# A change to a kernel

A Trainium2 kernel in raw Bass. Each change is traced through the code before it is run; then its result is given, and at the end why.

## The inputs

The reference program's inputs, by name, type and shape:

~~~text
L0_attn_x: float32 [8, 256, 128]
L0_attn_W_Q: float32 [128, 128]
L0_attn_W_K: float32 [128, 128]
L0_attn_W_V: float32 [128, 128]
L0_attn_W_O: float32 [128, 128]
L0_ffn_shared_gate: float32 [256, 128]
L0_ffn_shared_up: float32 [256, 128]
L0_ffn_shared_down: float32 [128, 256]
L0_ffn_gate_w: float32 [8, 128, 256]
L0_ffn_up_w: float32 [8, 128, 256]
L0_ffn_down_w: float32 [8, 256, 128]
L0_ffn_router_w: float32 [8, 128]
L0_ffn_routing_bias: float32 [8]
~~~

## The kernel

This version passes the check below. Parts that the changes do not touch are left out, as marked.

~~~python
import concourse.bass as bass
from concourse import mybir
from contextlib import ExitStack
def attention_moe_kernel(nc, x, w_proj, w_gu, w_dn, r_bias, rope, pick, shapes, out, xs, ys):
    fp32 = mybir.dt.float32
    fr = mybir.dt.float32r
    i32 = mybir.dt.int32
    ALU = mybir.AluOpType
    ACT = mybir.ActivationFunctionType
    AX = mybir.AxisListType
    TOK, D = x.shape
    NE = 8
    NX = NE + 1
    BLK = 512
    NB = TOK // BLK
    T = TOK // 128
    TB = BLK // 128
    SEQ = 256
    HEADS, HD = 16, 8
    SCALE = HD ** -0.5
    EPS = 1e-5
    PV, PO, PR = 512, 640, 768
    WP = w_proj.shape[1]
    TERMS = 3 * HD
    TERMS_MAX = TERMS + 2
    NT = 40
    BATCHES = [0, 4, 4, 2]
    assert sum(BATCHES) * 4 == NT and NT * 128 == xs.shape[0]
    PER = BATCHES[1]
    with ExitStack() as ctx:
        def sb(name, shape, dt=fp32):
            return ctx.enter_context(nc.sbuf_tensor(name, shape, dt))
        def sem(name):
            return ctx.enter_context(nc.semaphore(name))
# ... lines 35 to 39 left out
        gu_h = sb("gu_h", [128, NX * 512], fr)
        gu_l = sb("gu_l", [128, NX * 512], fr)
        dn = sb("dn", [128, NX * 2 * 128])
        sel = sb("sel", [128, 16, 128], fr)
        rope_t = sb("rope_t", [128, 2, BLK])
# ... lines 45 to 54 left out
        sg = sb("sg", [128, 2, 512])
        hid = sb("hid", [128, 2, 512])
        t1 = sb("t1", [128, BLK])
        t2 = sb("t2", [128, BLK])
        vh = sb("vh", [128, 2, BLK], fr)
        vl = sb("vl", [128, 2, BLK], fr)
        cx = sb("cx", [128, 4, BLK])
        cn = sb("cn", [128, TB, 128])
        ch = sb("ch", [128, BLK], fr)
        cl = sb("cl", [128, BLK], fr)
        rc = sb("rc", [128, TB, 16])
        tile_buf = sb("tile_buf", [128, 2048])
        xth = sb("xth", [128, 2, 512], fr)
        xtl = sb("xtl", [128, 2, 512], fr)
# ... lines 69 to 81 left out
        xs_t = tile_buf[:, 0:1024].rearrange("p (a j d) -> p a j d", a=2, j=4)
# ... lines 83 to 86 left out
        yb = spare[:, 0:1024].rearrange("p (a n) -> p a n", a=2)
        rt = spare[:, 1024:1536].rearrange("p (a n) -> p a n", a=4)
        small = spare[:, 1536:1664].rearrange("p (a n) -> p a n", a=8)
        st = spare[:, 1664:1760].rearrange("p (t k) -> p t k", t=T)
        mv = spare[:, 1760:1792].rearrange("p (t k) -> p t k", t=T)
        rbias = spare[:, 1792:1800]
        fin = cn.rearrange("p t n -> p (t n)")
        ident, tri, kone = cst[:, 0:128], cst[:, 128:256], cst[:, 256:257]
        steps, ramp = cst[:, 257:273], cst[0:1, 273:273 + NT]
        sc = ctx.enter_context(nc.psum_tensor("sc", [128, 4, 512], fp32))
        gu_p = ctx.enter_context(nc.psum_tensor("gu_p", [128, 2, 512], fp32))
        acc = ctx.enter_context(nc.psum_tensor("acc", [128, 512], fp32))
        misc = ctx.enter_context(nc.psum_tensor("misc", [128, 512], fp32))
        def sems(names):
            return [sem(n) for n in names.split()]
# ... lines 102 to 108 left out
        rt_ok, lg_ok, en_ok, mask_ok, cnt_ok, pos_ok, te_ok, sent = sems("rt_ok lg_ok en_ok mask_ok cnt_ok pos_ok te_ok sent")
        v_ok, vall_ok = sems("v_ok vall_ok")
        proj_ok, rope_ok, qk_ok, vh_ok, vl_ok = sems("proj_ok rope_ok qk_ok vh_ok vl_ok")
        pick_ok, qst_ok, kst_ok, vaug_ok = sems("pick_ok qst_ok kst_ok vaug_ok")
        a_ok, mx_ok, mt_ok, nmh_ok, nml_ok, mrow_ok = sems("a_ok mx_ok mt_ok nmh_ok nml_ok mrow_ok")
        b_ok, ex_ok, pv_ok, cx_ok, ct_ok, rc_ok, cn_ok = sems("b_ok ex_ok pv_ok cx_ok ct_ok rc_ok cn_ok")
        cnt2_ok, ch_ok, cl_ok, f_ok, ft_ok, o_ok, st_out = sems("cnt2_ok ch_ok cl_ok f_ok ft_ok o_ok st_out")
        g_ok, u_ok, silu_ok, h_ok, down_ok = sems("g_ok u_ok silu_ok h_ok down_ok")
        tx_ok, txh_ok, txl_ok, tg_ok, ts_ok, th_ok = sems("tx_ok txh_ok txl_ok tg_ok ts_ok th_ok")
        tht_ok, tt_ok, tdn_ok, ty_ok, y_st = sems("tht_ok tt_ok tdn_ok ty_ok y_st")
        got = [sem(f"got{n}") for n in range(NB)]
        sum_ok = sem("sum_ok")
        x_v = x.rearrange("(t p) d -> p t d", p=128)
        out_v = out.rearrange("(t p) d -> p t d", p=128)
        xs_v = xs.rearrange("(i p) d -> p i d", p=128)
        ys_v = ys.rearrange("(i p) d -> p i d", p=128)
        def tok(n):
            return bass.ds(n * BLK, BLK)
        def after(eng, sem_, count):
            if not isinstance(count, int) or count > 0:
                eng.wait_ge(sem_, count)
        def bank_of(w, hb):
            return (4 * w + hb) % 4
        def tiles(n):
            return 4 * BATCHES[n] if isinstance(n, int) else 4 * PER
        def batch0(n):
            return sum(BATCHES[:n]) if isinstance(n, int) else (n - 1) * PER
        block = ctx.enter_context(nc.Block())
        @block.sync
        def _(sp):
            for j in range(4):
                sp.dma_start(xr[:, 4 * j:4 * j + 4, :], x_v[:, 4 * j:4 * j + 4, :]).then_inc(ld_x[j], 16)
                if j == 0:
                    sp.dma_start(cst[:, :], shapes).then_inc(ld_c, 16)
            sp.dma_start(rbias[:, :], r_bias.rearrange("(a e) -> a e", a=1).to_broadcast([128, NE])).then_inc(ld_rb, 16)
            sp.dma_start(rope_t[:, :, :], rope).then_inc(ld_rope, 16)
            sp.wait_ge(zero_ok, 1)
            sp.dma_start(xs_v, mx[:, :].rearrange("p (a d) -> p a d", a=1).to_broadcast([128, NT, 128])).then_inc(xs0, 16)
            sp.dma_start(dn[:, :], w_dn).then_inc(ld_dn, 16)
            def load_rows(q, b):
                sp.dma_start(xs_t[:, b % 2, :, :], xs_v[:, bass.ds(q * 4, 4), :]).then_inc(ld_xs[b % 2], 16)
            def store_rows(q, b):
                sp.wait_ge(ty_ok, q + 1)
                sp.dma_start(ys_v[:, bass.ds(q * 4, 4), :], yb[:, b % 2, :].rearrange("p (j d) -> p j d", j=4)).then_inc(y_st, 16)
            def body(it, last):
                for b in range(tiles(it) // 4):
                    if b >= 2:
                        sp.wait_ge(tx_ok, batch0(it) + b - 1)
                        load_rows(batch0(it) + b, b)
                    if b >= 1:
                        store_rows(batch0(it) + b - 1, b - 1)
                if tiles(it):
                    b = tiles(it) // 4 - 1
                    store_rows(batch0(it) + b, b)
                sp.wait_ge(nml_ok, it + 1)
                sp.wait_ge(nmh_ok, it + 1)
                sp.dma_start(qst.bitcast(fp32)[TERMS:TERMS + 97:32, :, :], nmh.bitcast(fp32)[:, :]).then_inc(mrow_ok, 16)
                sp.dma_start(qst.bitcast(fp32)[TERMS + 1:TERMS + 98:32, :, :], nml.bitcast(fp32)[:, :]).then_inc(mrow_ok, 16)
                if not last:
                    if isinstance(it, int):
                        sp.wait_ge(sent, 16 * 2 * T)
                    else:
                        sp.wait_ge(y_st, it * 16 * PER)
                    for b in range(2):
                        load_rows(batch0(it + 1) + b, b)
            body(0, False)
            with sp.Fori(1, NB - 1) as it:
                body(it, False)
            body(NB - 1, True)
            for n in range(NB):
                sp.wait_ge(sum_ok, n + 1)
                sp.dma_start(out_v[:, n * TB:n * TB + TB, :], xr[:, n * TB:n * TB + TB, :]).then_inc(st_out, 16)
            sp.wait_ge(st_out, 16 * NB)
        @block.gpsimd
        def _(pool):
            def rope_sum(n, w):
                pool.wait_ge(rope_ok, n * 2 + w + 1)
                pool.tensor_tensor(t1[:, :], t1[:, :], t2[:, :], ALU.add).then_inc(qk_ok, 1)
            def low_part(n, w):
                pool.wait_ge(vh_ok, n * 2 + w + 1)
                pool.tensor_tensor(vl[:, w, :], t1[:, :], vh.bitcast(fp32)[:, w, :], ALU.subtract).then_inc(vl_ok, 1)
            def values(n):
                after(pool, pv_ok, n * 4)
                pool.tensor_copy(v_aug[:, :, :, 0:HD], v_all[:, bass.ds(n * TB, TB), :].rearrange("p t (h d) -> p t h d", d=HD)).then_inc(vaug_ok, 1)
            pool.memset(mx[:, :], 0.0).then_inc(zero_ok, 1)
            pool.memset(one[:, :], 1.0).then_inc(one_ok, 1)
            pool.memset(v_aug[:, :, :, :], 1.0).then_inc(vone_ok, 1)
            pool.wait_ge(wph_ok, 1)
            pool.tensor_tensor(wp_l[:, :], wp_raw, wp_h.bitcast(fp32)[:, :], ALU.subtract).then_inc(wpl_ok, 1)
            for e in range(NX):
                pool.wait_ge(guh_ok, e + 1)
                cols = slice(512 * e, 512 * e + 512)
                pool.tensor_tensor(gu_l[:, cols], gu_raw[:, cols], gu_h.bitcast(fp32)[:, cols], ALU.subtract).then_inc(gul_ok, 1)
                if e in (4, 6):
                    rope_sum(0, e // 2 - 2)
                    low_part(0, e // 2 - 2)
            pool.wait_ge(vone_ok, 1)
            pool.wait_ge(vall_ok, 4)
            values(0)
            pool.wait_ge(xs0, 16)
            pool.wait_ge(pos_ok, 1)
            def send(t):
                for s in range(2):
                    pool.indirect_dma_start(out=xs, out_offset=bass.IndirectOffsetOnAxis(ap=pos[:, s, t:t + 1], axis=0),
                                            in_=xn[:, t, :], in_offset=None).then_inc(sent, 16)
            def body(it, last):
                if not last:
                    rope_sum(it + 1, 0)
                    low_part(it + 1, 0)
                    rope_sum(it + 1, 1)
                    low_part(it + 1, 1)
                    values(it + 1)
            for t in range(10):
                send(t)
            body(0, False)
            for t in range(10, T):
                send(t)
            with pool.Fori(1, NB - 1) as it:
                body(it, False)
            pool.wait_ge(y_st, 16 * NT // 4)
            for t in range(T):
                for s in range(2):
                    pool.indirect_dma_start(out=y_got[:, s, t, :], out_offset=None, in_=ys,
                                            in_offset=bass.IndirectOffsetOnAxis(ap=pos[:, s, t:t + 1], axis=0)).then_inc(got[t // TB], 16)
        @block.scalar
        def _(act):
# ... lines 235 to 245 left out
            def gate_up_high(e):
                act.wait_ge(ld_gu[e // 3], 16)
                cols = slice(512 * e, 512 * e + 512)
                act.activation(gu_h[:, cols], gu_raw[:, cols], ACT.Copy).then_inc(guh_ok, 1)
# ... lines 250 to 255 left out
                gate_up_high(e)
            def high_part(n, w):
                act.wait_ge(qk_ok, n * 2 + w + 1)
                act.activation(vh[:, w, :], t1[:, :], ACT.Copy).then_inc(vh_ok, 1)
            def k_rows(n, hb):
                act.wait_ge(pick_ok, n * 8 + 4 + hb + 1)
                act.activation(kst[:, hb, :], sc[:, bank_of(1, hb), :], ACT.Identity, bias=kone).then_inc(kst_ok, 1)
# ... lines 263 to 276 left out
            def tile_high(it, b):
                q = batch0(it) + b
                act.wait_ge(tx_ok, q + 1)
                if b >= 2:
                    act.wait_ge(tg_ok, (q - 1) * 4)
                act.activation(xth[:, b % 2, :], acc[:, :], ACT.Copy).then_inc(txh_ok, 1)
            def tile_silu(it, s):
                i = batch0(it) * 4 + s
                act.wait_ge(tg_ok, i + 1)
                if s >= 2:
                    act.wait_ge(th_ok, i - 1)
                act.activation(sg_t[:, s % 2, :], gu_p[:, s % 2, 0:256], ACT.Silu).then_inc(ts_ok, 1)
            def tile_hidden_t(it, s):
                i = batch0(it) * 4 + s
                act.wait_ge(tht_ok, i + 1)
                if s >= 2:
                    act.wait_ge(tdn_ok, i - 1)
                act.activation(htb[:, s % 2, :], acc[:, 0:256], ACT.Copy).then_inc(tt_ok, 1)
            def tile_out(it, b):
                q = batch0(it) + b
                act.wait_ge(tdn_ok, q * 4 + 4)
                if b >= 2:
                    act.wait_ge(y_st, (q - 1) * 16)
                else:
                    act.wait_ge(ct_ok, it * 4)
                act.activation(yb[:, b % 2, :], misc[:, :], ACT.Copy).then_inc(ty_ok, 1)
            def silu(it, u):
                act.wait_ge(g_ok, it * 2 + u + 1)
                act.activation(sg[:, u, :], gu_p[:, 0, :], ACT.Silu).then_inc(silu_ok, 1)
            def body(it, last):
                n = tiles(it)
                if n:
                    tile_high(it, 0)
                for s in range(n + 2 if n else 0):
                    if s < n:
                        tile_silu(it, s)
                    if 1 <= s <= n:
                        tile_hidden_t(it, s - 1)
                    if s % 4 == 1 and s >= 5:
                        tile_out(it, (s - 5) // 4)
                    if s % 4 == 2 and s // 4 + 1 < n // 4:
                        tile_high(it, s // 4 + 1)
                act.wait_ge(mt_ok, it + 1)
                after(act, mrow_ok, it * 32)
                act.activation(nmh[:, :], sc[0:64, 0, 0:128], ACT.Copy, scale=-1.0).then_inc(nmh_ok, 1)
                for p in range(16):
                    hb, g = p // 4, p % 4
                    act.wait_ge(b_ok, it * 16 + p + 1)
                    after(act, pv_ok, it * 4 + max(hb - 1, 0))
                    act.activation(pt[:, hb % 2, g, :, :], sc[:, 2 * (p % 2):2 * (p % 2) + 2, :], ACT.Exp, scale=SCALE).then_inc(ex_ok, 1)
                silu(it, 0)
                silu(it, 1)
                act.wait_ge(cnt2_ok, it + 1)
                act.activation(ch[:, :], misc[:, :], ACT.Copy).then_inc(ch_ok, 1)
                if not last:
                    for hb in range(4):
                        k_rows(it + 1, hb)
                act.wait_ge(down_ok, it * 2 + 2)
                act.activation(fin, acc[:, :], ACT.Copy).then_inc(f_ok, 1)
            body(0, False)
            with act.Fori(1, NB - 1) as it:
# ... lines 338 to 340 left out
        def _(dve):
            chain = [0]
            def link(ins):
                chain[0] += 1
                ins.then_inc(dve_chain, 1)
                dve.wait_ge(dve_chain, chain[0])
# ... lines 347 to 362 left out
            for j in range(4):
                dve.wait_ge(xh_ok, j + 1)
                dve.tensor_tensor(xl[:, tok(j)], sc[:, j, :], xh.bitcast(fp32)[:, tok(j)], ALU.subtract).then_inc(xl_ok, 1)
            def rotate(n, w):
                dve.wait_ge(proj_ok, n * 2 + w + 1)
                after(dve, vl_ok, n * 2 + w)
                dve.tensor_tensor(t1[:, :], gu_p[:, 0, :], rope_t[:, 0, :], ALU.mult)
                dve.tensor_tensor(t2[:, :], gu_p[:, 1, :], rope_t[:, 1, :], ALU.mult).then_inc(rope_ok, 1)
            def high_part(n, w):
                dve.wait_ge(qk_ok, n * 2 + w + 1)
                dve.wait_ge(pick_ok, n * 8)
                dve.tensor_copy(vh[:, w, :], t1[:, :]).then_inc(vh_ok, 1)
            def q_rows(n, hb):
                dve.wait_ge(pick_ok, n * 8 + hb + 1)
                dve.tensor_copy(qst[:, hb, :], sc[:, bank_of(0, hb), :]).then_inc(qst_ok, 1)
# ... lines 378 to 433 left out
            def token_weights():
                later = small[:, 6, :].rearrange("p (a t) -> p a t", a=1).to_broadcast([128, NE, T])
                for s, op in enumerate((ALU.is_lt, ALU.is_ge)):
                    link(dve.tensor_tensor(et(counts), et(upto), later, op))
                    link(dve.tensor_tensor(counts, counts, rt[:, 2, :], ALU.mult))
                    link(dve.tensor_reduce(w_tok[:, s, :], per_t(et(counts)), AX.X, ALU.add))
            token_weights()
            def tile_low(it, b):
                dve.wait_ge(txh_ok, batch0(it) + b + 1)
                dve.tensor_tensor(xtl[:, b % 2, :], acc[:, :], xth.bitcast(fp32)[:, b % 2, :], ALU.subtract).then_inc(txl_ok, 1)
            def tile_hidden(it, s):
                i = batch0(it) * 4 + s
                dve.wait_ge(ts_ok, i + 1)
                if s >= 2:
                    dve.wait_ge(tht_ok, i - 1)
                dve.tensor_tensor(h_t[:, s % 2, :], gu_p[:, s % 2, 256:512], sg_t[:, s % 2, :], ALU.mult).then_inc(th_ok, 1)
            def hidden(it, u):
                dve.wait_ge(silu_ok, it * 2 + u + 1)
                dve.wait_ge(u_ok, it * 2 + u + 1)
                dve.tensor_tensor(hid[:, u, :], gu_p[:, 1, :], sg[:, u, :], ALU.mult).then_inc(h_ok, 1)
            def maxima(it, a):
                dve.wait_ge(a_ok, it * 16 + a + 1)
                dve.tensor_reduce(mx[:, 4 * a:4 * a + 4], sc[:, 2 * (a % 2):2 * (a % 2) + 2, :].rearrange("p b (q k) -> p (b q) k", q=2),
                                  AX.X, ALU.max).then_inc(mx_ok, 1)
            def body(it, last):
                n = tiles(it)
                if n:
                    tile_low(it, 0)
                for s in range(16):
                    if s < n:
                        tile_hidden(it, s)
                    if s == 0:
                        if isinstance(it, int) and it == 0:
                            dve.wait_ge(xs0, 16)
                        after(dve, mt_ok, it)
                    maxima(it, s)
                    if s < n and s % 4 == 2 and s // 4 + 1 < n // 4:
                        tile_low(it, s // 4 + 1)
                dve.wait_ge(nmh_ok, it + 1)
                dve.scalar_tensor_tensor(out=nml[:, :], in0=sc[0:64, 0, 0:128], scalar=-1.0, in1=nmh.bitcast(fp32)[:, :],
                                         op0=ALU.mult, op1=ALU.subtract).then_inc(nml_ok, 1)
                if not last:
                    rotate(it + 1, 0)
                    high_part(it + 1, 0)
                    rotate(it + 1, 1)
                    high_part(it + 1, 1)
                if n:
                    dve.wait_ge(y_st, (batch0(it) + n // 4) * 16)
                for hb in range(4):
                    dve.wait_ge(pv_ok, it * 4 + hb + 1)
                    after(dve, ct_ok, it * 4)
                    dve.tensor_copy(cx[:, hb, :], (misc, acc)[hb % 2][:, :]).then_inc(cx_ok, 1)
                    if last and hb > 0:
                        combine(hb - 1)
                hidden(it, 0)
                after(dve, ft_ok, it)
                for t in range(TB):
                    if t == 2:
                        hidden(it, 1)
                    dve.wait_ge(ct_ok, it * 4 + t + 1)
                    by_head = sc[:, t, :].rearrange("p (b g c) -> p b g c", g=4, c=32)
                    dve.reciprocal(rc[:, t, :].rearrange("p (b g) -> p b g", g=4), by_head[:, :, :, HD]).then_inc(rc_ok, 1)
                    dve.wait_ge(rc_ok, it * 4 + t + 1)
                    dve.tensor_tensor(cn[:, t, :].rearrange("p (g b d) -> p b g d", g=4, b=4), by_head[:, :, :, 0:HD],
                                      rc[:, t, :].rearrange("p (b g a) -> p b g a", g=4, a=1).to_broadcast([128, 4, 4, HD]),
                                      ALU.mult).then_inc(cn_ok, 1)
                dve.wait_ge(ch_ok, it + 1)
                dve.tensor_tensor(cl[:, :], misc[:, :], ch.bitcast(fp32)[:, :], ALU.subtract).then_inc(cl_ok, 1)
                if not last:
                    for hb in range(4):
                        q_rows(it + 1, hb)
                dve.wait_ge(ft_ok, it + 1)
                mine = xr[:, bass.ds(it * TB, TB), :]
                dve.tensor_tensor(mine, misc[:, :].rearrange("p (t d) -> p t d", t=TB), mine, ALU.add).then_inc(o_ok, 1)
            def combine(n):
                dve.wait_ge(got[n], 16 * 2 * TB)
                dve.wait_ge(o_ok, n + 1)
                for s in range(2):
                    for t in range(n * TB, n * TB + TB):
                        last_s = dve.scalar_tensor_tensor(out=xr[:, t, :], in0=y_got[:, s, t, :], scalar=w_tok[:, s, t:t + 1],
                                                          in1=xr[:, t, :], op0=ALU.mult, op1=ALU.add)
                    if s == 0:
                        link(last_s)
                last_s.then_inc(sum_ok, 1)
# ... lines 518 to 523 left out
        def _(pe):
            def three(dst, lhs_h, lhs_l, rhs_h, rhs_l, start=True, stop=True):
                pe.matmul(dst, lhs_h, rhs_h, start=start, stop=False)
                pe.matmul(dst, lhs_h, rhs_l, start=False, stop=False)
                return pe.matmul(dst, lhs_l, rhs_h, start=False, stop=stop)
            def wp(c, n=128):
                return wp_h[:, c:c + n], wp_l[:, c:c + n]
            def project(n, w):
                for s in range(2):
                    last = three(gu_p[:, s, :], *wp((2 * w + s) * 128), xh[:, tok(n)], xl[:, tok(n)])
                last.then_inc(proj_ok, 1)
            def pick_rows(n):
                for w in range(2):
                    pe.wait_ge(vl_ok, n * 2 + w + 1)
                    for hb in range(4):
                        if w == 1:
                            pe.wait_ge(qst_ok, n * 4 + hb + 1)
                        dst = sc[:, bank_of(w, hb), :]
                        pe.matmul(dst, sel[:, 8 * w + hb, :], vh[:, w, :], start=True, stop=False)
                        pe.matmul(dst, sel[:, 8 * w + 4 + hb, :], vl[:, w, :], start=False, stop=True).then_inc(pick_ok, 1)
# ... lines 544 to 573 left out
            pe.wait_ge(te_ok, 1)
            pe.wait_ge(pos_ok, 1)
            def gate_up(it, u):
                if u == 0:
                    if not isinstance(it, int) or it < NB - 1:
                        pe.wait_ge(rope_ok, (it + 1) * 2 + 2)
                else:
                    pe.wait_ge(silu_ok, it * 2 + u)
                three(gu_p[:, 0, :], gu_h[:, u * 128:u * 128 + 128], gu_l[:, u * 128:u * 128 + 128],
                      xh[:, tok(it)], xl[:, tok(it)]).then_inc(g_ok, 1)
                if u == 1:
                    pe.wait_ge(h_ok, it * 2 + u)
                o = 256 + u * 128
                three(gu_p[:, 1, :], gu_h[:, o:o + 128], gu_l[:, o:o + 128],
                      xh[:, tok(it)], xl[:, tok(it)]).then_inc(u_ok, 1)
            def down(it, u):
                pe.wait_ge(h_ok, it * 2 + u + 1)
                pe.matmul(acc[:, :], dn[:, u * 128:u * 128 + 128], hid[:, u, :], start=(u == 0), stop=(u == 1)).then_inc(down_ok, 1)
            def tile_rows(it, b):
                q = batch0(it) + b
                pe.wait_ge(ld_xs[b % 2], (q // 2 + 1) * 16 if isinstance(it, int) else (it - 1) * 8 * PER + (b // 2 + 1) * 16)
                if b == 0:
                    pe.wait_ge(f_ok, it)
                else:
                    pe.wait_ge(tt_ok, batch0(it) * 4 + 4 * b - 2)
                for j in range(4):
                    last = pe.transpose(acc[:, j * 128:j * 128 + 128], xs_t[:, b % 2, j, :], ident)
                last.then_inc(tx_ok, 1)
            def expert(it, s):
                return pe.value_load(tile_e[0:1, bass.ds(batch0(it) * 4 + s, 1)], min_val=1, max_val=NE)
            def tile_gate_up(it, s):
                i, b, j = batch0(it) * 4 + s, s // 4, s % 4
                e = expert(it, s)
                if j == 0:
                    pe.wait_ge(txl_ok, batch0(it) + b + 1)
                if s < 2:
                    pe.wait_ge(h_ok, it * 2)
                else:
                    pe.wait_ge(th_ok, i - 1)
                cols = bass.ds(e * 512, 512)
                three(gu_p[:, s % 2, :], xth[:, b % 2, j * 128:j * 128 + 128], xtl[:, b % 2, j * 128:j * 128 + 128],
                      gu_h[:, cols], gu_l[:, cols]).then_inc(tg_ok, 1)
            def tile_turn(it, s):
                i = batch0(it) * 4 + s
                pe.wait_ge(th_ok, i + 1)
                if s == 0 or s % 4 == 2 and s // 4 + 1 < tiles(it) // 4:
                    pe.wait_ge(txl_ok, batch0(it) + (s + 2) // 4 + 1)
                else:
                    pe.wait_ge(tt_ok, i)
                for c in range(2):
                    last = pe.transpose(acc[:, c * 128:c * 128 + 128], h_t[:, s % 2, c * 128:c * 128 + 128], ident)
                last.then_inc(tht_ok, 1)
            def tile_down(it, s):
                i, b, j = batch0(it) * 4 + s, s // 4, s % 4
                e = expert(it, s)
                pe.wait_ge(tt_ok, i + 1)
                if s == 0:
                    pe.wait_ge(o_ok, it)
                elif j == 0:
                    pe.wait_ge(ty_ok, batch0(it) + b)
                for c in range(2):
                    last = pe.matmul(misc[:, j * 128:j * 128 + 128], htb[:, s % 2, c * 128:c * 128 + 128],
                                     dn[:, bass.ds(e * 256 + c * 128, 128)], start=(c == 0), stop=(c == 1))
                last.then_inc(tdn_ok, 1)
            def scores(it, a):
                g, hb = a // 4, a % 4
                if a >= 2:
                    pe.wait_ge(mx_ok, it * 16 + a - 1)
                rows = slice(32 * g, 32 * g + TERMS)
                for b in range(2):
                    for qt in range(2):
                        q0 = b * SEQ + qt * 128
                        last = pe.matmul(sc[:, 2 * (a % 2) + b, qt * SEQ:qt * SEQ + SEQ], qst[rows, hb, q0:q0 + 128],
                                         kst[rows, hb, b * SEQ:b * SEQ + SEQ], start=True, stop=True)
                last.then_inc(a_ok, 1)
            def scores_t(it, p):
                hb, g = p // 4, p % 4
                if p >= 2:
                    pe.wait_ge(ex_ok, it * 16 + p - 1)
                rows = slice(32 * g, 32 * g + TERMS_MAX)
                for b in range(2):
                    for kt in range(2):
                        k0 = b * SEQ + kt * 128
                        last = pe.matmul(sc[:, 2 * (p % 2) + b, kt * SEQ:kt * SEQ + SEQ], kst[rows, hb, k0:k0 + 128],
                                         qst[rows, hb, b * SEQ:b * SEQ + SEQ], start=True, stop=True)
                last.then_inc(b_ok, 1)
            def context(it, hb, b, kt):
                bank = (misc, acc)[hb % 2]
                if (b, kt) == (0, 0):
                    pe.wait_ge(ex_ok, it * 16 + 4 * hb + 4)
                    context_bank(it, hb)
                for g in range(4):
                    last = pe.matmul(bank[32 * g:32 * g + 32, b * SEQ:b * SEQ + SEQ], v_aug[:, 2 * b + kt, 4 * g + hb, :],
                                     pt[:, hb % 2, g, b, kt * SEQ:kt * SEQ + SEQ], start=(kt == 0), stop=(kt == 1))
                if (b, kt) == (1, 1):
                    last.then_inc(pv_ok, 1)
            def context_bank(it, hb):
                if hb == 0:
                    pe.wait_ge(vaug_ok, it + 1)
                    if tiles(it):
                        pe.wait_ge(ty_ok, batch0(it) + tiles(it) // 4)
                    else:
                        pe.wait_ge(pos_ok, 1)
                elif hb == 1:
                    if tiles(it):
                        pe.wait_ge(tt_ok, batch0(it) * 4 + tiles(it))
                else:
                    pe.wait_ge(cx_ok, it * 4 + hb - 1)
            def body(it, last_block):
                n = tiles(it)
                if n:
                    tile_rows(it, 0)
                pe.wait_ge(qst_ok, it * 4 + 4)
                pe.wait_ge(kst_ok, it * 4 + 4)
                for s in range(18):
                    if s < n:
                        tile_gate_up(it, s)
                    if s < 16:
                        scores(it, s)
                    if s == 16:
                        pe.wait_ge(mx_ok, it * 16 + 16)
                        pe.transpose(sc[:, 0, 0:128], mx[:, :], ident).then_inc(mt_ok, 1)
                    if 1 <= s <= n:
                        tile_turn(it, s - 1)
                    if 2 <= s <= n + 1:
                        tile_down(it, s - 2)
                    if s < n and s % 4 == 2 and s // 4 + 1 < n // 4:
                        tile_rows(it, s // 4 + 1)
                if not last_block:
                    if n:
                        pe.wait_ge(th_ok, batch0(it) * 4 + n)
                    project(it + 1, 0)
                    pe.wait_ge(rope_ok, (it + 1) * 2 + 1)
                    project(it + 1, 1)
                pe.wait_ge(mrow_ok, it * 32 + 32)
                pe.wait_ge(nml_ok, it + 1)
                for p in range(16):
                    scores_t(it, p)
                    if p >= 4:
                        context(it, p // 4 - 1, p // 2 % 2, p % 2)
                    if p == 9:
                        gate_up(it, 0)
                for b in range(2):
                    for kt in range(2):
                        context(it, 3, b, kt)
                gate_up(it, 1)
                pe.wait_ge(cx_ok, it * 4 + 4)
                for t in range(TB):
                    for hb in range(4):
                        last = pe.transpose(sc[:, t, hb * 128:hb * 128 + 128], cx[:, hb, t * 128:t * 128 + 128], ident)
                    last.then_inc(ct_ok, 1)
                down(it, 0)
                for t in range(TB):
                    pe.wait_ge(cn_ok, it * 4 + t + 1)
                    last = pe.transpose(misc[:, t * 128:t * 128 + 128], cn[:, t, :], ident)
                last.then_inc(cnt2_ok, 1)
                if not last_block:
                    pick_rows(it + 1)
                pe.wait_ge(cl_ok, it + 1)
                three(acc[:, :], *wp(PO), ch[:, :], cl[:, :], start=False, stop=False)
                down(it, 1)
                pe.wait_ge(f_ok, it + 1)
                for t in range(TB):
                    last = pe.transpose(misc[:, t * 128:t * 128 + 128], fin[:, t * 128:t * 128 + 128], ident)
                last.then_inc(ft_ok, 1)
# ... lines 739 to 742 left out
def _rope_tables():
    import numpy as np
    hd, seq = 8, 256
    inv = (1.0 / np.float32(10000.0) ** (np.arange(0, hd, 2, dtype=np.float32) / np.float32(hd))).astype(np.float32)
    ang = np.outer(np.arange(seq, dtype=np.float32), inv).astype(np.float32)
    cos, sin = np.cos(ang), np.sin(ang)
    table = np.zeros((128, 2, 512), np.float32)
    for e in range(128):
        i = (e % hd) // 2
        table[e, 0] = np.tile(cos[:, i], 2)
        table[e, 1] = np.tile(sin[:, i], 2) * (1.0 if e % 2 else -1.0)
    return table
# ... lines 755 to 759 left out
        for hb in range(4):
# ... lines 761 to 768 left out
def kernel(**inputs):
# ... lines 770 to 780 left out
    down = np.concatenate([g["shared_down"].T[None], g["down_w"]], axis=0)
    w_dn = down.reshape(9, 2, 128, 128).transpose(2, 0, 1, 3).reshape(128, -1)
    pick, ones = _row_picks()
    arrays = {
        "in_x": g["x"].reshape(2048, 128), "in_w_proj": w_proj, "in_w_gu": w_gu, "in_w_dn": w_dn,
        "in_r_bias": g["routing_bias"], "in_rope": _rope_tables(), "in_pick": pick,
        "in_shapes": np.concatenate([np.eye(128), np.triu(np.ones((128, 128)), 1), ones,
                                     np.tile(128.0 * np.arange(16), (128, 1)),
                                     np.tile(np.arange(40.0), (128, 1))], axis=1).astype(np.float32),
# ... lines 790 to 792 left out
    args = [nc.dram_tensor(n, a.shape, _mybir.dt.from_np(a.dtype), kind="ExternalInput").ap() for n, a in arrays.items()]
    out = nc.dram_tensor("out_0", (2048, 128), _mybir.dt.float32, kind="ExternalOutput").ap()
    xs, ys = (nc.dram_tensor(n, (40 * 128, 128), _mybir.dt.float32).ap() for n in ("sorted_rows", "sorted_results"))
# ... lines 796 to 799 left out
~~~

## The check

Each version is built for the chip and then run in the instruction-level simulator with its race detector on. The run must end, and the outputs must be finite and agree with the reference within bounds. A version can fail by a data race, a semaphore race, a deadlock, NaN or inf, wrong values, a read of memory that it has not written, or a refusal by the build. The simulator fills memory that was never written with NaN and refuses most reads of bytes that still belong to an earlier tile.

## Change 1, to the kernel above

~~~diff
--- before.py
+++ after.py
@@ -90,6 +90,7 @@
         st = spare[:, 1664:1760].rearrange("p (t k) -> p t k", t=T)
         mv = spare[:, 1760:1792].rearrange("p (t k) -> p t k", t=T)
         rbias = spare[:, 1792:1800]
+        rot = [(t1[:, :], t2[:, :]), (sg[:, 0, :], sg[:, 1, :])]
         fin = cn.rearrange("p t n -> p (t n)")
         ident, tri, kone = cst[:, 0:128], cst[:, 128:256], cst[:, 256:257]
         steps, ramp = cst[:, 257:273], cst[0:1, 273:273 + NT]
@@ -133,6 +134,8 @@
             return 4 * BATCHES[n] if isinstance(n, int) else 4 * PER
         def batch0(n):
             return sum(BATCHES[:n]) if isinstance(n, int) else (n - 1) * PER
+        def rows_bank(b):
+            return gu_p[:, 1, :] if b == 0 else acc[:, :]
         block = ctx.enter_context(nc.Block())
         @block.sync
         def _(sp):
@@ -151,14 +154,10 @@
                 sp.wait_ge(ty_ok, q + 1)
                 sp.dma_start(ys_v[:, bass.ds(q * 4, 4), :], yb[:, b % 2, :].rearrange("p (j d) -> p j d", j=4)).then_inc(y_st, 16)
             def body(it, last):
+                for b in range(2, tiles(it) // 4):
+                    sp.wait_ge(tx_ok, batch0(it) + b - 1)
+                    load_rows(batch0(it) + b, b)
                 for b in range(tiles(it) // 4):
-                    if b >= 2:
-                        sp.wait_ge(tx_ok, batch0(it) + b - 1)
-                        load_rows(batch0(it) + b, b)
-                    if b >= 1:
-                        store_rows(batch0(it) + b - 1, b - 1)
-                if tiles(it):
-                    b = tiles(it) // 4 - 1
                     store_rows(batch0(it) + b, b)
                 sp.wait_ge(nml_ok, it + 1)
                 sp.wait_ge(nmh_ok, it + 1)
@@ -183,10 +182,10 @@
         def _(pool):
             def rope_sum(n, w):
                 pool.wait_ge(rope_ok, n * 2 + w + 1)
-                pool.tensor_tensor(t1[:, :], t1[:, :], t2[:, :], ALU.add).then_inc(qk_ok, 1)
+                pool.tensor_tensor(rot[w][0], *rot[w], ALU.add).then_inc(qk_ok, 1)
             def low_part(n, w):
                 pool.wait_ge(vh_ok, n * 2 + w + 1)
-                pool.tensor_tensor(vl[:, w, :], t1[:, :], vh.bitcast(fp32)[:, w, :], ALU.subtract).then_inc(vl_ok, 1)
+                pool.tensor_tensor(vl[:, w, :], rot[w][0], vh.bitcast(fp32)[:, w, :], ALU.subtract).then_inc(vl_ok, 1)
             def values(n):
                 after(pool, pv_ok, n * 4)
                 pool.tensor_copy(v_aug[:, :, :, 0:HD], v_all[:, bass.ds(n * TB, TB), :].rearrange("p t (h d) -> p t h d", d=HD)).then_inc(vaug_ok, 1)
@@ -218,10 +217,10 @@
                     rope_sum(it + 1, 1)
                     low_part(it + 1, 1)
                     values(it + 1)
-            for t in range(10):
+            for t in range(13):
                 send(t)
             body(0, False)
-            for t in range(10, T):
+            for t in range(13, T):
                 send(t)
             with pool.Fori(1, NB - 1) as it:
                 body(it, False)
@@ -256,7 +255,7 @@
                 gate_up_high(e)
             def high_part(n, w):
                 act.wait_ge(qk_ok, n * 2 + w + 1)
-                act.activation(vh[:, w, :], t1[:, :], ACT.Copy).then_inc(vh_ok, 1)
+                act.activation(vh[:, w, :], rot[w][0], ACT.Copy).then_inc(vh_ok, 1)
             def k_rows(n, hb):
                 act.wait_ge(pick_ok, n * 8 + 4 + hb + 1)
                 act.activation(kst[:, hb, :], sc[:, bank_of(1, hb), :], ACT.Identity, bias=kone).then_inc(kst_ok, 1)
@@ -279,7 +278,7 @@
                 act.wait_ge(tx_ok, q + 1)
                 if b >= 2:
                     act.wait_ge(tg_ok, (q - 1) * 4)
-                act.activation(xth[:, b % 2, :], acc[:, :], ACT.Copy).then_inc(txh_ok, 1)
+                act.activation(xth[:, b % 2, :], rows_bank(b), ACT.Copy).then_inc(txh_ok, 1)
             def tile_silu(it, s):
                 i = batch0(it) * 4 + s
                 act.wait_ge(tg_ok, i + 1)
@@ -302,11 +301,10 @@
                 act.activation(yb[:, b % 2, :], misc[:, :], ACT.Copy).then_inc(ty_ok, 1)
             def silu(it, u):
                 act.wait_ge(g_ok, it * 2 + u + 1)
-                act.activation(sg[:, u, :], gu_p[:, 0, :], ACT.Silu).then_inc(silu_ok, 1)
+                act.wait_ge(vl_ok, it * 2 + 2)
+                act.activation(sg[:, u, :], acc[:, :], ACT.Silu).then_inc(silu_ok, 1)
             def body(it, last):
                 n = tiles(it)
-                if n:
-                    tile_high(it, 0)
                 for s in range(n + 2 if n else 0):
                     if s < n:
                         tile_silu(it, s)
@@ -319,19 +317,21 @@
                 act.wait_ge(mt_ok, it + 1)
                 after(act, mrow_ok, it * 32)
                 act.activation(nmh[:, :], sc[0:64, 0, 0:128], ACT.Copy, scale=-1.0).then_inc(nmh_ok, 1)
+                silu(it, 0)
+                silu(it, 1)
                 for p in range(16):
                     hb, g = p // 4, p % 4
                     act.wait_ge(b_ok, it * 16 + p + 1)
                     after(act, pv_ok, it * 4 + max(hb - 1, 0))
                     act.activation(pt[:, hb % 2, g, :, :], sc[:, 2 * (p % 2):2 * (p % 2) + 2, :], ACT.Exp, scale=SCALE).then_inc(ex_ok, 1)
-                silu(it, 0)
-                silu(it, 1)
+                if not last:
+                    tile_high(it + 1, 0)
                 act.wait_ge(cnt2_ok, it + 1)
                 act.activation(ch[:, :], misc[:, :], ACT.Copy).then_inc(ch_ok, 1)
                 if not last:
                     for hb in range(4):
                         k_rows(it + 1, hb)
-                act.wait_ge(down_ok, it * 2 + 2)
+                act.wait_ge(down_ok, it + 1)
                 act.activation(fin, acc[:, :], ACT.Copy).then_inc(f_ok, 1)
             body(0, False)
             with act.Fori(1, NB - 1) as it:
@@ -365,13 +365,16 @@
                 dve.tensor_tensor(xl[:, tok(j)], sc[:, j, :], xh.bitcast(fp32)[:, tok(j)], ALU.subtract).then_inc(xl_ok, 1)
             def rotate(n, w):
                 dve.wait_ge(proj_ok, n * 2 + w + 1)
-                after(dve, vl_ok, n * 2 + w)
-                dve.tensor_tensor(t1[:, :], gu_p[:, 0, :], rope_t[:, 0, :], ALU.mult)
-                dve.tensor_tensor(t2[:, :], gu_p[:, 1, :], rope_t[:, 1, :], ALU.mult).then_inc(rope_ok, 1)
+                if w == 0:
+                    after(dve, vl_ok, n * 2)
+                elif not (isinstance(n, int) and n == 0):
+                    dve.wait_ge(h_ok, n * 2)
+                dve.tensor_tensor(rot[w][0], gu_p[:, 0, :], rope_t[:, 0, :], ALU.mult)
+                dve.tensor_tensor(rot[w][1], gu_p[:, 1, :], rope_t[:, 1, :], ALU.mult).then_inc(rope_ok, 1)
             def high_part(n, w):
                 dve.wait_ge(qk_ok, n * 2 + w + 1)
                 dve.wait_ge(pick_ok, n * 8)
-                dve.tensor_copy(vh[:, w, :], t1[:, :]).then_inc(vh_ok, 1)
+                dve.tensor_copy(vh[:, w, :], rot[w][0]).then_inc(vh_ok, 1)
             def q_rows(n, hb):
                 dve.wait_ge(pick_ok, n * 8 + hb + 1)
                 dve.tensor_copy(qst[:, hb, :], sc[:, bank_of(0, hb), :]).then_inc(qst_ok, 1)
@@ -440,7 +443,7 @@
             token_weights()
             def tile_low(it, b):
                 dve.wait_ge(txh_ok, batch0(it) + b + 1)
-                dve.tensor_tensor(xtl[:, b % 2, :], acc[:, :], xth.bitcast(fp32)[:, b % 2, :], ALU.subtract).then_inc(txl_ok, 1)
+                dve.tensor_tensor(xtl[:, b % 2, :], rows_bank(b), xth.bitcast(fp32)[:, b % 2, :], ALU.subtract).then_inc(txl_ok, 1)
             def tile_hidden(it, s):
                 i = batch0(it) * 4 + s
                 dve.wait_ge(ts_ok, i + 1)
@@ -450,15 +453,13 @@
             def hidden(it, u):
                 dve.wait_ge(silu_ok, it * 2 + u + 1)
                 dve.wait_ge(u_ok, it * 2 + u + 1)
-                dve.tensor_tensor(hid[:, u, :], gu_p[:, 1, :], sg[:, u, :], ALU.mult).then_inc(h_ok, 1)
+                dve.tensor_tensor(hid[:, u, :], misc[:, :], sg[:, u, :], ALU.mult).then_inc(h_ok, 1)
             def maxima(it, a):
                 dve.wait_ge(a_ok, it * 16 + a + 1)
                 dve.tensor_reduce(mx[:, 4 * a:4 * a + 4], sc[:, 2 * (a % 2):2 * (a % 2) + 2, :].rearrange("p b (q k) -> p (b q) k", q=2),
                                   AX.X, ALU.max).then_inc(mx_ok, 1)
             def body(it, last):
                 n = tiles(it)
-                if n:
-                    tile_low(it, 0)
                 for s in range(16):
                     if s < n:
                         tile_hidden(it, s)
@@ -474,7 +475,11 @@
                                          op0=ALU.mult, op1=ALU.subtract).then_inc(nml_ok, 1)
                 if not last:
                     rotate(it + 1, 0)
+                hidden(it, 0)
+                if not last:
                     high_part(it + 1, 0)
+                hidden(it, 1)
+                if not last:
                     rotate(it + 1, 1)
                     high_part(it + 1, 1)
                 if n:
@@ -482,14 +487,13 @@
                 for hb in range(4):
                     dve.wait_ge(pv_ok, it * 4 + hb + 1)
                     after(dve, ct_ok, it * 4)
-                    dve.tensor_copy(cx[:, hb, :], (misc, acc)[hb % 2][:, :]).then_inc(cx_ok, 1)
+                    dve.tensor_copy(cx[:, hb, :], (acc, misc)[hb % 2][:, :]).then_inc(cx_ok, 1)
                     if last and hb > 0:
                         combine(hb - 1)
-                hidden(it, 0)
+                if not last:
+                    tile_low(it + 1, 0)
                 after(dve, ft_ok, it)
                 for t in range(TB):
-                    if t == 2:
-                        hidden(it, 1)
                     dve.wait_ge(ct_ok, it * 4 + t + 1)
                     by_head = sc[:, t, :].rearrange("p (b g c) -> p b g c", g=4, c=32)
                     dve.reciprocal(rc[:, t, :].rearrange("p (b g) -> p b g", g=4), by_head[:, :, :, HD]).then_inc(rc_ok, 1)
@@ -574,30 +578,32 @@
             pe.wait_ge(te_ok, 1)
             pe.wait_ge(pos_ok, 1)
             def gate_up(it, u):
-                if u == 0:
-                    if not isinstance(it, int) or it < NB - 1:
-                        pe.wait_ge(rope_ok, (it + 1) * 2 + 2)
-                else:
-                    pe.wait_ge(silu_ok, it * 2 + u)
-                three(gu_p[:, 0, :], gu_h[:, u * 128:u * 128 + 128], gu_l[:, u * 128:u * 128 + 128],
+                if u == 1:
+                    pe.wait_ge(silu_ok, it * 2 + 1)
+                elif tiles(it):
+                    pe.wait_ge(tt_ok, batch0(it) * 4 + tiles(it))
+                three(acc[:, :], gu_h[:, u * 128:u * 128 + 128], gu_l[:, u * 128:u * 128 + 128],
                       xh[:, tok(it)], xl[:, tok(it)]).then_inc(g_ok, 1)
                 if u == 1:
-                    pe.wait_ge(h_ok, it * 2 + u)
+                    pe.wait_ge(h_ok, it * 2 + 1)
+                elif tiles(it):
+                    pe.wait_ge(ty_ok, batch0(it) + tiles(it) // 4)
+                else:
+                    pe.wait_ge(pos_ok, 1)
                 o = 256 + u * 128
-                three(gu_p[:, 1, :], gu_h[:, o:o + 128], gu_l[:, o:o + 128],
+                three(misc[:, :], gu_h[:, o:o + 128], gu_l[:, o:o + 128],
                       xh[:, tok(it)], xl[:, tok(it)]).then_inc(u_ok, 1)
             def down(it, u):
-                pe.wait_ge(h_ok, it * 2 + u + 1)
-                pe.matmul(acc[:, :], dn[:, u * 128:u * 128 + 128], hid[:, u, :], start=(u == 0), stop=(u == 1)).then_inc(down_ok, 1)
+                pe.matmul(acc[:, :], dn[:, u * 128:u * 128 + 128], hid[:, u, :], start=(u == 0), stop=False)
             def tile_rows(it, b):
                 q = batch0(it) + b
                 pe.wait_ge(ld_xs[b % 2], (q // 2 + 1) * 16 if isinstance(it, int) else (it - 1) * 8 * PER + (b // 2 + 1) * 16)
                 if b == 0:
-                    pe.wait_ge(f_ok, it)
+                    pe.wait_ge(rope_ok, it * 2 + 2)
                 else:
                     pe.wait_ge(tt_ok, batch0(it) * 4 + 4 * b - 2)
                 for j in range(4):
-                    last = pe.transpose(acc[:, j * 128:j * 128 + 128], xs_t[:, b % 2, j, :], ident)
+                    last = pe.transpose(rows_bank(b)[:, j * 128:j * 128 + 128], xs_t[:, b % 2, j, :], ident)
                 last.then_inc(tx_ok, 1)
             def expert(it, s):
                 return pe.value_load(tile_e[0:1, bass.ds(batch0(it) * 4 + s, 1)], min_val=1, max_val=NE)
@@ -607,7 +613,7 @@
                 if j == 0:
                     pe.wait_ge(txl_ok, batch0(it) + b + 1)
                 if s < 2:
-                    pe.wait_ge(h_ok, it * 2)
+                    pe.wait_ge(txl_ok, batch0(it) + 1)
                 else:
                     pe.wait_ge(th_ok, i - 1)
                 cols = bass.ds(e * 512, 512)
@@ -616,7 +622,9 @@
             def tile_turn(it, s):
                 i = batch0(it) * 4 + s
                 pe.wait_ge(th_ok, i + 1)
-                if s == 0 or s % 4 == 2 and s // 4 + 1 < tiles(it) // 4:
+                if s == 0:
+                    pe.wait_ge(f_ok, it)
+                elif s % 4 == 2 and s // 4 + 1 < tiles(it) // 4:
                     pe.wait_ge(txl_ok, batch0(it) + (s + 2) // 4 + 1)
                 else:
                     pe.wait_ge(tt_ok, i)
@@ -658,7 +666,7 @@
                                          qst[rows, hb, b * SEQ:b * SEQ + SEQ], start=True, stop=True)
                 last.then_inc(b_ok, 1)
             def context(it, hb, b, kt):
-                bank = (misc, acc)[hb % 2]
+                bank = (acc, misc)[hb % 2]
                 if (b, kt) == (0, 0):
                     pe.wait_ge(ex_ok, it * 16 + 4 * hb + 4)
                     context_bank(it, hb)
@@ -670,19 +678,13 @@
             def context_bank(it, hb):
                 if hb == 0:
                     pe.wait_ge(vaug_ok, it + 1)
-                    if tiles(it):
-                        pe.wait_ge(ty_ok, batch0(it) + tiles(it) // 4)
-                    else:
-                        pe.wait_ge(pos_ok, 1)
+                    pe.wait_ge(silu_ok, it * 2 + 2)
                 elif hb == 1:
-                    if tiles(it):
-                        pe.wait_ge(tt_ok, batch0(it) * 4 + tiles(it))
+                    pe.wait_ge(h_ok, it * 2 + 2)
                 else:
                     pe.wait_ge(cx_ok, it * 4 + hb - 1)
             def body(it, last_block):
                 n = tiles(it)
-                if n:
-                    tile_rows(it, 0)
                 pe.wait_ge(qst_ok, it * 4 + 4)
                 pe.wait_ge(kst_ok, it * 4 + 4)
                 for s in range(18):
@@ -703,26 +705,30 @@
                     if n:
                         pe.wait_ge(th_ok, batch0(it) * 4 + n)
                     project(it + 1, 0)
+                gate_up(it, 0)
+                if not last_block:
                     pe.wait_ge(rope_ok, (it + 1) * 2 + 1)
                     project(it + 1, 1)
+                gate_up(it, 1)
                 pe.wait_ge(mrow_ok, it * 32 + 32)
                 pe.wait_ge(nml_ok, it + 1)
                 for p in range(16):
                     scores_t(it, p)
                     if p >= 4:
                         context(it, p // 4 - 1, p // 2 % 2, p % 2)
-                    if p == 9:
-                        gate_up(it, 0)
                 for b in range(2):
                     for kt in range(2):
                         context(it, 3, b, kt)
-                gate_up(it, 1)
+                pe.wait_ge(cx_ok, it * 4 + 3)
+                down(it, 0)
+                down(it, 1)
+                if not last_block:
+                    tile_rows(it + 1, 0)
                 pe.wait_ge(cx_ok, it * 4 + 4)
                 for t in range(TB):
                     for hb in range(4):
                         last = pe.transpose(sc[:, t, hb * 128:hb * 128 + 128], cx[:, hb, t * 128:t * 128 + 128], ident)
                     last.then_inc(ct_ok, 1)
-                down(it, 0)
                 for t in range(TB):
                     pe.wait_ge(cn_ok, it * 4 + t + 1)
                     last = pe.transpose(misc[:, t * 128:t * 128 + 128], cn[:, t, :], ident)
@@ -730,8 +736,7 @@
                 if not last_block:
                     pick_rows(it + 1)
                 pe.wait_ge(cl_ok, it + 1)
-                three(acc[:, :], *wp(PO), ch[:, :], cl[:, :], start=False, stop=False)
-                down(it, 1)
+                three(acc[:, :], *wp(PO), ch[:, :], cl[:, :], start=False).then_inc(down_ok, 1)
                 pe.wait_ge(f_ok, it + 1)
                 for t in range(TB):
                     last = pe.transpose(misc[:, t * 128:t * 128 + 128], fin[:, t * 128:t * 128 + 128], ident)
~~~

### Trace

1. Hunks in order.
- `rot`: w=0 keeps t1/t2; w=1 uses sg[:,0], sg[:,1].
- `rows_bank(b)`: batch 0 transposes go to gu_p bank 1, the others to acc.
- SP: loads b≥2 before all stores (xs_t, tx_ok, ty_ok, y_st).
- Pool: rope_sum/low_part use `rot`; 13 sends before body(0), 3 after.
- ACT: tile_high reads rows_bank; silu reads acc and waits vl_ok; both silus before the exps; tile_high(it+1,0) after them; down_ok is waited at it+1.
- DVE: rotate waits h_ok for w=1; hidden reads misc and moves around the rotates; cx banks swap; tile_low(it+1,0) follows cx.
- PE: gate_up writes acc (gate) and misc (up), before scores_t; down loses its own wait and inc; tile_rows(it+1,0) moves into body(it); three(PO) ends the acc group.

2. Does sharing sg between rope and silu collide? Block `it`: rotate(it,1) writes sg, rope_sum adds into sg[:,0], low_part(it,1) reads it and raises vl_ok to 2it+2. `act.wait_ge(vl_ok, it * 2 + 2)` precedes the silu write; sg[:,1] was read by rope_sum, which precedes low_part through qk_ok and vh_ok. The other direction: rotate(it+1,1) waits `h_ok, n * 2` = 2it+2, so both hidden reads are complete. rotate(0,1) has no wait, and none of the printed code writes sg before it. rotate(n,0) keeps vl_ok 2n for t1/t2. The sharing is ordered both ways.

3. gu_p bank 1 for batch 0. project(it+1,1) fills banks 0 and 1, and rotate(it+1,1) reads them and gives rope_ok 2(it+1)+2. tile_rows(it+1,0) waits `rope_ok, it * 2 + 2` with its argument it+1: the same number (4 for block 1, 8 for block 3). ACT then DVE read the bank (txh_ok, txl_ok), and tile_gate_up(it+1,0) and (…,1) both wait `txl_ok, batch0(it) + 1` before overwriting banks 0 and 1. Bank 0 was last read by the same rotate. At the other end project(it+1,0) waits th_ok for all n tiles; with n=0 PE has already waited qst_ok 4, which follows the rope of block 0.

4. Load counts for the moved tile_rows. From body(0), it+1=1 is an int: q=0, ld_xs[0] ≥ 16. From the loop at it=1: (2-1)*32+16=48, loads on slot 0 being 2 for block 1 plus 1. At it=2: 64+16=80, five loads. batch0(3)=8 by either formula. Right on every trip.

5. Does the early tile_rows deadlock? Block 0: PE reaches it after context(0,3) and cx_ok 3. SP loads only after `sent` = 512, and sends 13 to 15 come after values(1), which needs pv_ok 4. That increment is already issued, at context(0,3). Pool's rope work before values(1) needs rotate(1,1), which needs h_ok 2, reached by gate_up(0,1) earlier on PE. DVE can copy cx without the send. So it moves. In the loop, SP waits y_st 16·PER·it; its stores need only ty_ok, given before silu on ACT. ACT then waits tx_ok in tile_high(it+1,0), after the last exp, so it blocks nothing that PE needs earlier. DVE waits txh_ok after all four cx copies, and PE needs cx_ok 4it+4 only afterwards. No cycle there.

6. SP order. Load b=2 waits tx_ok batch0+1, already met in the previous block; load 3 waits batch0+2, the transposes at s=2. Neither needs a store. tile_out(2) needs y_st (q-1)*16, and store 0 becomes issuable once load 3 is out, with s=2 long past at s=13. For block 3, `range(2, 2)` is empty. The slot reuse is guarded by tx_ok.

7. The middle handshake, block 2 (n=16, batch0=4). gate_up(2,0) waits tt_ok 32, then ty_ok 8. ACT gives both before nmh and silu(2,0). DVE: nml, rotate(3,0), hidden(2,0) on silu_ok 5 and u_ok 5, giving h_ok 5. PE: rope_ok 7, project(3,1), gate_up(2,1) on silu_ok 5 for acc, then h_ok 5 for misc. ACT silu 1 takes g_ok 6; hidden(2,1) gives h_ok 6; rotate(3,1) follows. high_part(3,0) sits between and needs only Pool's rope_sum and pick_ok 24, both reachable. Last block: tt_ok 40, ty_ok 10, with tile_out at s=5 and 9 providing ty. The chain runs.

8. acc and misc afterwards. Context hb 0 writes acc after silu_ok 2it+2; hb 1 writes misc after h_ok 2it+2; hb 2 and 3 wait cx_ok for the copy two back, and DVE's `(acc, misc)[hb % 2]` matches PE. down waits cx_ok 4it+3, so the hb 2 copy from acc is done. The h_ok it needs was met at hb 1. down(0) starts, down(1) and three add, three stops; between them PE writes gu_p, sc and misc only, so the bits of acc's bank are not cleared. The Trainium skill's PSUM page gives the zero region as the whole bank, so a separate bank matters here. down_ok rises once per block, matching `it + 1`. cnt2 writes misc after cx_ok 4it+4.

9. tile_turn at s=0 writes acc: `f_ok, it` covers the fin copy of block it-1. At s=2 the txl wait for batch 1 stays, because that batch still uses acc. tile_down at s=0 keeps o_ok for misc.

10. xth/xtl slot 0 is rewritten early by tile_high(it+1,0) and tile_low. The last readers are matmuls of batch b=2, earlier on PE; tx_ok comes from a later transpose, and the TensorE page states that MATMULs complete in program order. hid[u] rewritten: u_ok of block it comes from matmuls after down(it-1). Both hold.

11. Earlier gate_up(0,0): are the weights and acc ready? gu_l columns 0:512 are written at e=0 on Pool; PE's pick_rows waits vl_ok 2, raised after e=6 on that queue. acc gets no wait when tiles are 0, where the first context once followed vaug_ok. PE has waited pos_ok, te_ok, qst_ok and kst_ok and seen mx_ok 16, which follow DVE's and ACT's setup work. Which engine reads acc in setup lies in left-out lines, so this remains a small unknown. The left-out buffer views (xn, y_got, wp_raw) are likewise not judged.

12. Operands: Pool touches only SBUF (t1, t2, sg, vl, vh); DVE's hidden has one PSUM input, misc, and one SBUF input, sg. Legal.

13. Weighing: no fault found on the printed lines. The riskiest new access is the batch 0 transpose into gu_p bank 1, closed by `pe.wait_ge(rope_ok, it * 2 + 2)` and the txl_ok wait. The remaining doubt is acc in block 0. The forecast is a pass.

Verdict before the run: it passes the check (chance of passing: 81 in 100).

### Result

The version failed with a semaphore race.

~~~text
SemaphoreRace: Activation (I-720) waits for semaphore $186 y_st >= 16, which can be met by SP (I-107) (incremented it to 16) and also by SP (I-115) (incremented it to 32): on hardware the wait may pass after either.
~~~

## Trying a fix

Activation's wait is `tile_out` at block 1, b=2: `(q - 1) * 16` is 16 and must mean store 0, which frees its half of `yb`. SP's I-107 and I-115 are stores 0 and 1. Store 1 waits only `ty_ok` 2, given by `tile_out` b=1 before Activation's wait, so its increment follows neither that wait nor store 0's increment. Formerly load 2 stood between the stores: PE's `ld_xs[0]` wait, before `tile_out` b=1, put store 0's completion ahead of store 1. The new loop `for b in range(2, tiles(it) // 4):` issues both loads first and loses that. The wait for 32 at b=3 has the same gap. A repair must order each store after the previous store's increment; a wait in `store_rows` serves every pair and keeps the early loads.

~~~diff
--- before.py
+++ after.py
@@ -152,4 +152,6 @@
                 sp.dma_start(xs_t[:, b % 2, :, :], xs_v[:, bass.ds(q * 4, 4), :]).then_inc(ld_xs[b % 2], 16)
             def store_rows(q, b):
+                if b > 0:
+                    sp.wait_ge(y_st, q * 16)
                 sp.wait_ge(ty_ok, q + 1)
                 sp.dma_start(ys_v[:, bass.ds(q * 4, 4), :], yb[:, b % 2, :].rearrange("p (j d) -> p j d", j=4)).then_inc(y_st, 16)
~~~

Store q now follows `y_st` at q*16, so its increment comes after all those that Activation's waits for 16 and 32 count. At b=0 the previous block's `sp.wait_ge(y_st, it * 16 * PER)` already orders the blocks, and block 1 starts from zero. SP waits only for stores it has issued, so no deadlock cycle arises. The counts hold on both loop trips and in block 3. The remaining risk is a second fault hidden by the first, in left-out buffer views or setup reads of `acc`. Chance of passing: 83 in 100.

The patched version passed the check.

The run confirms the patch; the patched version was not run on a chip. It cures the fault: store q is not issued before `y_st` reaches q*16. The loads stay early, but adjacent stores in a block no longer overlap, even where Activation waits for neither, as in block 3. "A repair must order each store after the previous store's increment" is too strong: a separate semaphore for each `yb` slot would also serve.

## Why change 1 failed

The Trainium skill's DMA page states the rule: two in-flight DMAs that share a semaphore can fill a count with early engine completions. The protection before the change was likely that load 2's completion covered store 0: both span 128 partitions, and by the same page each engine's semaphore write lands after its earlier writes.

On a chip ACT could overwrite slot 0 while store 0 still reads it; not run.

The trace in hindsight. Step 6 went wrong. Its statements about the loads are true, "Neither needs a store" among them, but of the `(q-1)*16` wait it asked only whether store 0 "becomes issuable once load 3 is out". It tested whether SP could progress and whether `xs_t` reuse was guarded. It never asked whether store 1 could be in flight by the time the count is read.

The printed code could answer that: between the two stores `sp.wait_ge(ty_ok, q + 1)` is the only wait, and ACT gives `ty_ok` 2 at s=9, before the third `tile_out` at s=13. The removed interleaving was worth tracing too.

Step 13 then forecast a pass, although the fault stood in printed lines, and named the gu_p bank 1 transpose as the riskiest access and `acc` in block 0 as the remaining doubt. The recounts in step 4 (48 and 80) hold.

To carry over. When a change reorders DMAs on a queue, take each wait for an intermediate count of a shared DMA semaphore and check that every increment which the wait does not count is ordered either after the wait or after the increments that it counts; a load formerly between two stores may have carried that order.
